# A change to a kernel

A Trainium2 kernel in raw Bass. Each change is traced through the code before it is run; then its result is given, and at the end why.

## The inputs

From the reference program:

~~~python
kernel_name = 'mk_flamingo_gated_d2_seqx_r8_19c38b'
~~~

The reference program's inputs, by name, type and shape:

~~~text
x: float32 [8, 128, 512]
ctx_4096: float32 [8, 128, 512]
mask_1x1xSxS2_ff0: float32 [1, 1, 128, 128]
g_xattn: float32 [2]
g_ffn: float32 [2]
L0_xattn_q_proj_w: float32 [4096, 512]
L0_xattn_k_proj_w: float32 [1024, 512]
L0_xattn_v_proj_w: float32 [1024, 512]
L0_xattn_o_proj_w: float32 [512, 4096]
L0_xattn_q_norm_w: float32 [128]
L0_xattn_k_norm_w: float32 [128]
L0_ffn_up: float32 [16, 32, 128]
L0_ffn_down: float32 [16, 128, 32]
L0_ffn_perm: int32 [512]
L1_xattn_Wt: float32 [128, 128]
L1_xattn_Wp: float32 [128, 128]
L1_xattn_Wg: float32 [128, 128]
L1_xattn_Wz: float32 [128, 16]
L1_xattn_gn_w: float32 [128]
L1_xattn_gn_b: float32 [128]
L1_ffn_gate_w: float32 [8, 512]
L1_ffn_gate_b: float32 [8]
L1_ffn_expert_w: float32 [8, 512, 512]
L1_ffn_expert_b: float32 [8, 512]
~~~

## The kernel

This version passes the check below. Parts that the changes do not touch are left out, as marked.

~~~python
from contextlib import ExitStack
import concourse.bass as bass
from concourse.bass import IndirectOffsetOnAxis
from concourse import mybir
F32 = mybir.dt.float32
F32R = mybir.dt.float32r
I32 = mybir.dt.int32
ALU = mybir.AluOpType
ACT = mybir.ActivationFunctionType
LN_EXP_SET = "natural_log_exp_and_others"
AX_X = mybir.AxisListType.X
P = 128
B = 8
HB = B // 2
D = 512
KT = D // P
# ... lines 17 to 20 left out
E = 8
# ... lines 22 to 32 left out
SLOTS = 6
# ... lines 34 to 36 left out
QTOK = 2 * P
HALVES = ((0, HB), (HB, B))
THIRDS = ((0, HB), (HB, HB + 2), (HB + 2, B))
# ... lines 40 to 46 left out
def newton_rsqrt(eng, sem, count, half, seed, tmp, out, three_halves):
# ... lines 48 to 51 left out
    eng.tensor_tensor(tmp, three_halves[:, 0:tmp.shape[1]], tmp, ALU.subtract).then_inc(sem, 1)
# ... lines 53 to 58 left out
def updates_with_stats(dve, s, update, updated, bn_done, mv_done, xval_done, groups):
    for lo, hi in groups:
        for i in range(lo, hi + 2):
            if i < hi:
                update(i).then_inc(updated, 1)
            if lo + 1 <= i <= hi:
                dve.wait_ge(updated, i)
                dve.bn_stats(s.bn[:, i - 1, :], s.x[:, i - 1, :]).then_inc(bn_done, 1)
            if i >= lo + 2:
                dve.wait_ge(bn_done, i - 1)
                dve.bn_aggr(s.mv[:, i - 2, :], s.bn[:, i - 2, :]).then_inc(mv_done, 1)
        layernorm_var(dve, s, mv_done, hi, slice(lo, hi)).then_inc(xval_done, 1)
# ... lines 71 to 73 left out
def layernorm_var(dve, s, step, count, cols):
    dve.wait_ge(step, count)
    return dve.tensor_scalar(s.xval[:, cols], s.mv[:, cols, 1], EPS, 0.5, ALU.add, ALU.mult)
# ... lines 77 to 81 left out
    def sem(self, name):
        self.sems.append(self.nc.alloc_semaphore(name))
        return self.sems[-1]
# ... lines 85 to 87 left out
def project_kv(nc, d, s):
    with ExitStack() as ctx:
# ... lines 90 to 135 left out
        kv_ps = s.ps[0:3]
        kT_ps = s.ps[3:5]
        xT_ps = s.ps[5:7]
# ... lines 139 to 144 left out
        def _(sp):
# ... lines 146 to 149 left out
            for dst, src in ((s.ident[:, :], d.ident), (qw[:, :], d.qw), (kw[:, :], d.kw),
# ... lines 151 to 154 left out
            for dst, src in ((s.up[:, :, :], d.up), (s.down[:, :], d.down), (s.perm_col[:, :], d.perm_col),
                             (s.wt[:, :], d.wt), (s.wzT[:, :], d.wzT), (s.wgT[:, :], d.wgT), (s.wpT[:, :], d.wpT),
                             (s.group_mean[:, :], d.group_mean), (s.gn_w[:, :], d.gn_w), (s.gn_b[:, :], d.gn_b)):
# ... lines 158 to 227 left out
        def _(pool):
            pool.memset(s.c15[:, :], 1.5).then_inc(s.c15_set, 1)
            pool.wait_ge(s.c15_set, 1)
            for i in range(NK):
                pool.wait_ge(sumsq_done, i + 1)
                reached(pool, rstd_done, i)
                pool.tensor_scalar(val[:, i % 2, :], ss[:, i % 2, :], 0.5 / P, 0.5 * EPS, ALU.mult, ALU.add)\
# ... lines 235 to 244 left out
        def _(dve):
            dve.memset(s.eps[:, :], EPS).then_inc(s.eps_set, 1)
            def split_w(w, kts):
                for kt in kts:
# ... lines 249 to 256 left out
                    dve.tensor_tensor(w_lo[:, w % 2, kt, :], w_raw[:, w % 2, kt, :],
                                      w_hi[:, w % 2, kt, :].bitcast(F32), ALU.subtract).then_inc(w_lo_done, 1)
            for kt in range(KT):
                split_w(0, [kt])
                dve.wait_ge(ctx_hi_done, kt + 1)
                dve.tensor_tensor(ctx_lo[:, kt, 0:HALF], ctx_raw[:, kt, 0:HALF], ctx_hi[:, kt, 0:HALF].bitcast(F32),
                                  ALU.subtract).then_inc(ctx_lo_done, 1)
            dve.wait_ge(small_ld, 16 * 5)
            dve.tensor_tensor(qkw[:, :], qw[:, :], kw[:, :], ALU.mult).then_inc(qkw_done, 1)
            for kt in range(KT):
                dve.wait_ge(ctx_hi_done, KT + kt + 1)
                dve.tensor_tensor(ctx_lo[:, kt, HALF:T], ctx_raw[:, kt, HALF:T], ctx_hi[:, kt, HALF:T].bitcast(F32),
                                  ALU.subtract).then_inc(ctx_lo_done, 1)
            dve.wait_ge(qkw_done, 1)
            for i in range(NU):
# ... lines 272 to 294 left out
                if i == HB + B:
                    dve.wait_ge(stats_step, 2 * B)
                    dve.tensor_scalar(xval[:, :], mv[:, :, 1], EPS, 0.5, ALU.add, ALU.mult).then_inc(xval_done, 1)
                if XT0 - 1 <= i < XT0 - 1 + B:
# ... lines 299 to 301 left out
                    dve.tensor_scalar(xln[:, n % 2, :], s.x[:, n, :], mv[:, n, 0:1], xrstd[:, n:n + 1],
                                      ALU.subtract, ALU.mult).then_inc(xln_done, 1)
                if XT0 <= i < XT0 + B:
                    n = i - XT0
                    dve.wait_ge(xT_hi_done, n + 1)
                    dve.tensor_tensor(s.xT_lo[:, :, n * P:(n + 1) * P], blocks(xT_ps[n % 2][:, :]),
                                      s.xT_hi[:, :, n * P:(n + 1) * P].bitcast(F32), ALU.subtract)\
                        .then_inc(xT_lo_done, 1)
        @block.tensor
        def _(pe):
            for i in range(NU):
# ... lines 313 to 318 left out
                tok = slice(b * P, (b + 1) * P)
                for kt in range(KT):
# ... lines 321 to 324 left out
                    hi, lo = w_hi[:, w % 2, kt, :], w_lo[:, w % 2, kt, :]
                    pe.matmul(kv_ps[i % 3][:, :], ctx_hi[:, kt, tok], hi, start=(kt == 0), stop=False)
                    pe.matmul(kv_ps[i % 3][:, :], ctx_lo[:, kt, tok], hi, start=False, stop=False)
                    last = pe.matmul(kv_ps[i % 3][:, :], ctx_hi[:, kt, tok], lo, start=False, stop=(kt == KT - 1))
                last.then_inc(kv_done, 1)
                if 2 <= i < NK + 2:
# ... lines 331 to 335 left out
                    for h in range(HG):
                        last = pe.transpose(kT_ps[n % 2][:, h * P:(h + 1) * P], k_sb[:, n % 2, h * P:(h + 1) * P],
                                            s.ident[:, :])
                    last.then_inc(kT_done, 1)
                if XT0 <= i < XT0 + B:
# ... lines 341 to 343 left out
                    for kt in range(KT):
                        last = pe.transpose(xT_ps[n % 2][:, kt * P:(kt + 1) * P], xln[:, n % 2, kt * P:(kt + 1) * P],
                                            s.ident[:, :])
# ... lines 347 to 349 left out
def attention(nc, d, s, block):
    with ExitStack() as ctx:
# ... lines 352 to 404 left out
        xT_ps, z_ps = [s.ps[i] for i in (0, 1, 4, 5)], [s.ps[i] for i in (0, 3, 0, 1)]
        def after(u, b, g, last):
            return isinstance(g, int) and g == G - 1 and b == last
        q_ps, o_ps = s.ps[0:2], s.ps[2:4]
        ss_ps, s_ps, pT_ps, oT_ps = s.ps[4], s.ps[5], s.ps[6], s.ps[7]
# ... lines 410 to 430 left out
        LN2_LAST = {HB - 1: slice(0, HB), HB + 1: slice(HB, HB + 2), B - 1: slice(HB + 2, B)}
        C45 = LN2_LAST[HB + 1]
        def unit_of(b):
            return b // HB, b % HB, slice(b // HB * HALF, (b // HB + 1) * HALF)
        @block.sync
        def _(sp):
# ... lines 437 to 469 left out
            for dst, src in ((s.gate_w[:, :, :], d.gate_w), (s.gate_b[:, :], d.gate_b), (s.eid[:, :], d.eid),
# ... lines 471 to 481 left out
        def _(act):
# ... lines 483 to 563 left out
            def copy_z(*bs):
                for n in bs:
# ... lines 566 to 579 left out
        def _(pool):
            def v_split(u, b, g, odd):
                pool.wait_ge(v_hi_done, u + 1)
                pool.tensor_tensor(v_lo[:, b % 4, :], v_raw[:, b, :], v_hi[:, b % 4, :].bitcast(F32), ALU.subtract)\
# ... lines 584 to 588 left out
            def wq_split(kt):
                def stage(u, b, g, odd):
# ... lines 591 to 593 left out
                    pool.tensor_tensor(wq_lo[odd][:, kt, :], wq_raw[:, kt, :], wq_hi[odd][:, kt, :].bitcast(F32),
                                       ALU.subtract).then_inc(wq_lo_done, 1)
                return stage
            def wo_split(h):
                def stage(u, b, g, odd):
# ... lines 599 to 601 left out
                    pool.tensor_tensor(wo_lo[odd][:, h, :], wo_raw[:, h, :], wo_hi[odd][:, h, :].bitcast(F32),
                                       ALU.subtract).then_inc(wo_lo_done, 1)
# ... lines 604 to 614 left out
            def normalise_x(n):
                pool.tensor_scalar(xln2[:, n, :], s.x[:, n, :], mv[:, n, 0:1], s.xrstd[:, n:n + 1],
                                   ALU.subtract, ALU.mult).then_inc(xln_done[0], 1)
# ... lines 618 to 638 left out
        def _(dve):
            dve.memset(qeps[:, :], P * EPS).then_inc(qeps_set, 1)
            dve.memset(s.ones[:, :], 1.0).then_inc(s.ones_set, 1)
# ... lines 642 to 644 left out
            dve.tensor_copy(s.ones_r[:, :], s.ones[:, :]).then_inc(s.ones_set, 1)
            for k in range(EXTRA):
                dve.memset(s.steps[:, k:k + 1], float(P * (k + 1))).then_inc(s.ones_set, 1)
            dve.tensor_reduce(same[:, :], s.ident[:, :].rearrange("p (q t) -> p t q", t=ROWS), axis=AX_X, op=ALU.add)\
# ... lines 649 to 652 left out
            def oT_split(u, b, g, odd):
                dve.wait_ge(oT_hi_done, u + 1)
                dve.tensor_tensor(oT_lo[:, :], oT_ps[:, :], oT_hi[:, :].bitcast(F32), ALU.subtract)\
                    .then_inc(oT_lo_done, 1)
            def mask_max(u, b, g, odd):
# ... lines 658 to 662 left out
                for h in range(HG):
                    cols = slice(h * P, (h + 1) * P)
                    last = dve.scalar_tensor_tensor(out=p_sb[:, b % 2, cols], in0=s_ps[:, cols],
                                                    scalar=rstd[:, c, h * HB + bb:h * HB + bb + 1], in1=mask[:, :],
                                                    op0=ALU.mult, op1=ALU.add)
# ... lines 668 to 671 left out
            def pick_sums(u, b, g, odd):
# ... lines 673 to 682 left out
                dve.tensor_reduce(ss[:, c, :], picked[:, :, :], axis=AX_X, op=ALU.add).then_inc(sumsq_done, 1)
            def q_half(u, b, g, odd):
# ... lines 685 to 689 left out
                dve.tensor_scalar(val[:, c, :], ss[:, c, :], 0.5, 0.5 * P * EPS, ALU.mult, ALU.add).then_inc(half_done, 1)
# ... lines 691 to 694 left out
            def pT_split(u, b, g, odd):
                dve.wait_ge(pT_hi_done, u + 1)
                dve.tensor_tensor(pT_lo[:, :], pT_ps[:, :], pT_hi[:, :].bitcast(F32), ALU.subtract)\
                    .then_inc(pT_lo_done, 1)
            def accumulate(u, b, g, odd):
                dve.wait_ge(o_done, u + 1)
                reached(dve, acc_done, u)
                dve.scalar_tensor_tensor(out=s.x[:, b, :], in0=o_ps[b % 2][:, :], scalar=s.tgates[:, 0:1],
                                         in1=s.x[:, b, :], op0=ALU.mult, op1=ALU.add).then_inc(acc_done, 1)
# ... lines 704 to 709 left out
            def split_bias(u, b, g, odd):
                if isinstance(g, int) and g == 0 and b == B - 1:
                    dve.wait_ge(s.exp_b_split, 1)
                    dve.tensor_tensor(s.exp_b_lo[:, :], s.exp_b[:, :], s.exp_b_hi[:, :].bitcast(F32), ALU.subtract)\
# ... lines 714 to 720 left out
            def normalise_ln2(u, b, g, odd):
                if after(u, b, g, HB - 1):
# ... lines 723 to 725 left out
                    for n in (2, 3):
                        dve.tensor_scalar(xln2[:, n, :], s.x[:, n, :], mv[:, n, 0:1], s.xrstd[:, n:n + 1],
                                          ALU.subtract, ALU.mult).then_inc(xln_done[1], 1)
            def normalise_ln2_45(u, b, g, odd):
                if after(u, b, g, HB + 1):
                    dve.wait_ge(xrstd_done, 2)
                    for n in (HB, HB + 1):
                        dve.tensor_scalar(xln2[:, n, :], s.x[:, n, :], mv[:, n, 0:1], s.xrstd[:, n:n + 1],
                                          ALU.subtract, ALU.mult).then_inc(xln_done[1], 1)
# ... lines 735 to 743 left out
        def _(pe):
# ... lines 745 to 754 left out
            def q_proj(u, b, g, odd):
# ... lines 756 to 758 left out
                head = slice(h * P, (h + 1) * P)
                for kt in range(KT):
                    if b == 0 and not (isinstance(g, int) and g == 0):
                        pe.wait_ge(wq_lo_done, 4 * g - 3 + kt)
                    hi, lo = wq_hi[odd][:, kt, head], wq_lo[odd][:, kt, head]
                    xh, xl = s.xT_hi[:, kt, toks], s.xT_lo[:, kt, toks]
                    pe.matmul(q_ps[b % 2][:, :], hi, xh, start=(kt == 0), stop=False)
                    pe.matmul(q_ps[b % 2][:, :], hi, xl, start=False, stop=False)
                    last = pe.matmul(q_ps[b % 2][:, :], lo, xh, start=False, stop=(kt == KT - 1))
                last.then_inc(q_done, 1)
            def sum_squares(u, b, g, odd):
# ... lines 770 to 775 left out
                for q in range(P // ROWS):
                    last = pe.matmul(ss_ps[q * ROWS:(q + 1) * ROWS, :], s.ones[:, 0:ROWS], heads[:, :, :, q, :],
                                     start=True, stop=True)
                last.then_inc(ss_done, 1)
            def p_transpose(u, b, g, odd):
                pe.wait_ge(p_done, u + 1)
                reached(pe, pT_lo_done, u)
                for h in range(HG):
                    last = pe.transpose(pT_ps[:, h * P:(h + 1) * P], p_sb[:, b % 2, h * P:(h + 1) * P],
                                        s.ident[:, :])
# ... lines 786 to 808 left out
            def transpose_x(u, b, g, odd):
                if after(u, b, g, HB - 1):
# ... lines 811 to 815 left out
                    for n in range(HB):
                        pe.wait_ge(xln_done[n // 2], n % 2 + 1)
                        for kt in range(KT):
                            last = pe.transpose(xT_ps[n][:, kt * P:(kt + 1) * P], xln2[:, n, kt * P:(kt + 1) * P],
                                                s.ident[:, :])
                        last.then_inc(xT_done, 1)
            def transpose_x45(u, b, g, odd):
                if after(u, b, g, HB + 1):
                    pe.wait_ge(xT_copied[1], 3)
                    pe.wait_ge(xT_copied[0], 1)
                    for n in (HB, HB + 1):
                        pe.wait_ge(xln_done[1], n - 1)
                        for kt in range(KT):
                            last = pe.transpose(xT_ps[n - 2][:, kt * P:(kt + 1) * P], xln2[:, n, kt * P:(kt + 1) * P],
                                                s.ident[:, :])
# ... lines 831 to 852 left out
                [(scores, 0), (sum_squares, 4), (z01, 0), (p_transpose, -1), (z2, -1), (transpose_x45, -4), (o_proj, -2),
                 (transpose_x, -4), (values, -1), (z3, -1)])
def middle(nc, d, s, block):
    with ExitStack() as ctx:
        m = Mem(nc, ctx)
        mv, xval, xseed, xtmp, xrstd = s.mv, s.xval, s.xseed, s.xtmp, s.xrstd
        xshift = m.sb("xshift3", [P, B])
        hid, xln2 = s.hid, s.hid
        xT, yU, xg, yT = s.xT2, s.yU, s.xg, s.yT
        mT = s.mT
        zbn = m.sb("zbn", [P, B, 6])
        xln3, negm, yvar, yu = (m.sb(n, [P, B]) for n in ("xln3_ln", "neg_mean3", "yvar", "yu"))
        dev = m.sb("dev", [P, B])
        ctx_res, xln, prod = s.ctx_res, s.xln3, s.prod
        row, att, yval = m.sb("att_row", [P, B]), m.sb("att", [P, B]), m.sb("yval", [P, B])
        yln, yseed, ytmp, yrstd = (m.sb(n, [P, B]) for n in ("yln", "yseed", "ytmp", "yrstd"))
        xval_done, xln_ln, xseed_done = s.xval2_done, s.xln2_ln, s.xseed2_done
        newton, xrstd_done = s.xnewton2, s.xrstd2_done
        xln_done, xT_done, xT_copied = s.xln2_done, s.xT2_done, s.xT2_copied
        ctx_nat_ld = s.ctx_nat_ld
        xT_stored = [m.sem(f"xT2_stored{c}") for c in range(3)]
        gathered = [m.sem(f"xg_gathered{n}") for n in range(3 * KT)]
# ... lines 875 to 884 stand in the diff
        bn_done, mv_done = m.sem("bn3_done"), m.sem("mv3_done")
        xln3_ln, xseed3_done, xrstd3_done = m.sem("xln3_ln"), m.sem("xseed3_done"), m.sem("xrstd3_done")
        newton4, negm_done = m.sem("newton_y"), m.sem("neg_mean3_done")
        newton3, xshift3_done, xln3_done = m.sem("newton3"), m.sem("xshift3_done"), m.sem("xln3_done")
        p_done, row_done, att_done = m.sem("pp_done"), m.sem("row_done"), m.sem("att_done")
        att_step, yval_done = m.sem("att_step"), m.sem("yval_done")
        yln_done, yseed_done, yrstd_done = m.sem("yln_done"), m.sem("yseed_done"), m.sem("yrstd_done")
        res_done, ctx_scaled, centred = m.sem("res_done"), m.sem("ctx_scaled"), m.sem("centred")
        s.res_done, s.centred, s.row_done, s.p_done, s.att_done = res_done, centred, row_done, p_done, att_done
        s.g_copied3, s.yrstd_done, s.xln3_done = g_copied, yrstd_done, xln3_done
        xT_ps, z_ps = {6: s.ps[0], 7: s.ps[1]}, {4: s.ps[6], 5: s.ps[7], 6: s.ps[2], 7: s.ps[3]}
        up_ps = [s.pairs[i] for i in (3, 2, 1)]
        yT_ps, g_ps = s.ps[0:2], s.ps[6:8]
        y_ps, p_ps, sm_ps = [s.ps[i] for i in (0, 2, 3)], [s.ps[i] for i in (4, 5, 0, 2)], s.ps[1]
# ... lines 899 to 904 stand in the diff
            q, jt = divmod(k - KT, KT)
            return jt, slice(HALF + q * QTOK, HALF + (q + 1) * QTOK)
        def hidden(k, j):
            if k < KT:
                return hid[:, 4 * (k % 2) + 2 * j:4 * (k % 2) + 2 * j + 2, :]
            return hid[:, 2 * (k % 4):2 * (k % 4) + 2, :].rearrange("p a (c n) -> p (a c) n", n=QTOK)[:, 2 * j:2 * j + 2, :]
        def hidden_free(k):
            return 0 if k < 2 else k - 1 if k < KT else (k - KT) // 2 + 3 if k < 2 * KT else k - 3
        @block.sync
        def _(sp):
            for pair in range(HB):
                c = (0, 0, 1, 2)[pair]
                by_act, by_dve = ((2, 0), (3, 1), (4, 2), (0, 4))[pair]
                reached(sp, xT_copied[1], by_act)
                reached(sp, xT_copied[0], by_dve)
                lo = THIRDS[c][0] * P
# ... lines 921 to 930 stand in the diff
            for e in (4, 5, 0, 1, 2, 3):
                sp.dma_start(s.exp_w[:, e, :, :], d.exp_w[e]).then_inc(s.exp_ld[e // 2], 16)
        @block.scalar
        def _(act):
            def copy_z(b):
                act.wait_ge(z_done, b + 1)
                act.activation(s.z[:, b, :], z_ps[b][:, :], ACT.Copy).then_inc(z_copied[1], 1)
            copy_z(4)
            copy_z(5)
            act.wait_ge(xval_done, 3)
            act.activation(xtmp[:, C67], xval[:, C67], ACT.Ln, scale=2.0).then_inc(xln_ln, 1)
            act.wait_ge(xln_ln, 3)
            act.activation(xseed[:, C67], xtmp[:, C67], ACT.Exp, scale=-0.5).then_inc(xseed_done, 1)
            copy_z(6)
            def copy_g(b):
                act.wait_ge(g_done, b + 1)
                act.activation(s.g[:, b, :], g_ps[b % 2][:, :], ACT.Copy).then_inc(g_copied, 1)
            def seed3(c):
                cols = slice(*THIRDS[c])
                act.wait_ge(mv_done, THIRDS[c][1])
                reached(act, xrstd3_done, c)
# ... lines 952 to 960 stand in the diff
            act.preload_act_table(ACT.Gelu)
            for k in range(PACKS):
                toks = pack(k)[1]
                if k < 2:
                    act.wait_ge(xT_done, HB + 2 + 2 * k)
                reached(act, down_done, hidden_free(k))
                for j in range(2):
                    act.wait_ge(up_done, 4 * k + 2 * j + 2)
                    act.activation(hidden(k, j), up_ps[(2 * k + j) % 3][:, :, 0:toks.stop - toks.start], ACT.Gelu)\
                        .then_inc(gelu_done, 1)
            act.preload_act_table_set(LN_EXP_SET)
            def centre(*bs):
# ... lines 973 to 992 stand in the diff
            act.activation(yseed[:, :], yln[:, :], ACT.Exp, scale=-0.5).then_inc(yseed_done, 1)
        @block.gpsimd
        def _(pool):
            def scale_ctx(bs):
                for b in bs:
                    pool.tensor_scalar(ctx_res[:, b, :], s.ctx_nat[:, b, :], s.tgates[:, 1:2], s.tb[:, 0:1],
                                       ALU.mult, ALU.add).then_inc(ctx_scaled, 1)
            def scatter(c, jt):
                lo, hi = THIRDS[c]
                pool.wait_ge(yT_copied, c * KT + jt + 1)
                pool.indirect_dma_start(out=d.yT_scr[c],
                                        out_offset=IndirectOffsetOnAxis(ap=s.perm_col[:, jt:jt + 1], axis=0),
                                        in_=yT[:, jt, lo * P:hi * P], in_offset=None).then_inc(scattered[c], 16)
            def rstd3(c):
                cols = slice(*THIRDS[c])
                pool.wait_ge(xseed3_done, c + 1)
                pool.wait_ge(xval3_done, c + 1)
                newton_rsqrt(pool, newton3, 3 * c, xval[:, cols], xseed[:, cols], xtmp[:, cols], xrstd[:, cols],
                             s.c15).then_inc(xrstd3_done, 1)
                pool.wait_ge(xrstd3_done, c + 1)
                pool.wait_ge(negm_done, c + 1)
                pool.tensor_tensor(xshift[:, cols], negm[:, cols], xrstd[:, cols], ALU.mult).then_inc(xshift3_done, 1)
            def add_ctx(*bs):
                for b in bs:
                    pool.wait_ge(ctx_scaled, b + 1)
                    pool.wait_ge(x_done, b + 1)
                    pool.tensor_tensor(ctx_res[:, b, :], s.x[:, b, :], ctx_res[:, b, :], ALU.add).then_inc(res_done, 1)
            def gather(c):
                lo, hi = THIRDS[c]
                pool.wait_ge(xT_stored[c], 16 * (hi - lo) // 2)
                for jt in range(KT):
                    pool.indirect_dma_start(out=xg[:, jt, lo * P:hi * P], out_offset=None, in_=d.xT_scr[c],
# ... lines 1025 to 1029 left out
            pool.wait_ge(col_step, 2)
# ... lines 1031 to 1050 left out
        def _(dve):
# ... lines 1052 to 1054 left out
            def normalise2(b):
                dve.tensor_scalar(xln2[:, b, :], s.x[:, b, :], mv[:, b, 0:1], xrstd[:, b:b + 1],
                                  ALU.subtract, ALU.mult).then_inc(xln_done[1], 1)
# ... lines 1058 to 1060 left out
            def z_stats(b):
# ... lines 1062 to 1064 left out
                dve.bn_aggr(s.zmv[:, b, :], zbn[:, b, :]).then_inc(zmv_done, 1)
            dve.tensor_tensor(s.tw[:, :], s.gn_w[:, :], s.tgates[:, 1:2], ALU.mult).then_inc(col_step, 1)
            dve.tensor_tensor(s.tb[:, :], s.gn_b[:, :], s.tgates[:, 1:2], ALU.mult).then_inc(col_step, 1)
# ... lines 1068 to 1072 left out
            normalise2(7)
            copy_z(7)
            copy_xT(6)
            copy_xT(7)
            z_stats(0)
            for k in range(PACKS):
                jt, toks = pack(k)
                dve.wait_ge(down_done, k + 1)
                dve.tensor_copy(yT[:, jt, toks], yT_ps[k % 2][:, 0:toks.stop - toks.start]).then_inc(yT_copied, 1)
                if k < B - 1:
                    z_stats(k + 1)
            def update_x(b):
                dve.wait_ge(y_done, b + 1)
                return dve.scalar_tensor_tensor(out=s.x[:, b, :], in0=y_ps[b % 3][:, :], scalar=s.tgates[:, 2:3],
                                                in1=s.x[:, b, :], op0=ALU.mult, op1=ALU.add)
            def negate_mean(c):
                cols = slice(*THIRDS[c])
                dve.tensor_scalar(negm[:, cols], mv[:, cols, 0], -1.0, None, ALU.mult).then_inc(negm_done, 1)
            def product(b):
                dve.wait_ge(p_done, b + 1)
                reached(dve, row_done, b - 1)
                dve.wait_ge(g_copied, b + 1)
# ... lines 1095 to 1123 stand in the diff
                product(b)
            dve.wait_ge(att_done, 1)
            dve.wait_ge(gvar_copied, 1)
            dve.tensor_tensor(yu[:, :], att_ps[:, 0:B], s.gvar[:, :], ALU.mult).then_inc(att_step, 1)
            dve.wait_ge(att_step, 1)
            dve.tensor_tensor(yvar[:, :], att_ps[:, 0:B], yu[:, :], ALU.mult).then_inc(att_step, 1)
            dve.tensor_scalar(att[:, :], att_ps[:, 0:B], 16.0, s.tw[:, 0:1], ALU.mult, ALU.mult).then_inc(att_step, 1)
            dve.wait_ge(att_step, 2)
            dve.tensor_scalar(yval[:, :], yvar[:, :], EPS, 0.5, ALU.add, ALU.mult).then_inc(yval_done, 1)
            dve.wait_ge(yseed_done, 1)
            dve.wait_ge(yval_done, 1)
            newton_rsqrt(dve, newton4, 0, yval[:, :], yseed[:, :], ytmp[:, :], yrstd[:, :], s.c15).then_inc(yrstd_done, 1)
            dve.wait_ge(yrstd_done, 1)
            dve.wait_ge(att_step, 3)
            dve.tensor_tensor(s.a_col[:, :], att[:, :], yrstd[:, :], ALU.mult).then_inc(s.a_done, 1)
        @block.tensor
        def _(pe):
            def z_product(b):
                pe.matmul(z_ps[b][:, :], mT[:, :], s.ctx_nat[:, b, :], start=True, stop=True).then_inc(z_done, 1)
            def g_product(b):
# ... lines 1144 to 1150 stand in the diff
                                        yU[:, kt, b * P:(b + 1) * P], s.ident[:, :])
                last.then_inc(y_done, 1)
            def p_product(b):
                pe.wait_ge(xln3_done, b + 1)
                if b in (2, 3):
                    pe.wait_ge(x_done, b + 5)
                reached(pe, row_done, b - 3)
                pe.matmul(p_ps[b % 4][:, :], s.wpT[:, :], xln[:, b % HB, :], start=True, stop=True)\
                    .then_inc(p_done, 1)
            pe.wait_ge(s.pT_lo_done, UNITS)
            z_product(4)
            pe.wait_ge(s.oT_lo_done, UNITS)
            z_product(5)
            pe.wait_ge(s.acc_done, UNITS)
            z_product(6)
            z_product(7)
            def transpose_x(b):
                pe.wait_ge(xln_done[1], b - 1)
                pe.wait_ge(s.z_copied[1], b - 3)
                for kt in range(KT):
                    last = pe.transpose(xT_ps[b][:, kt * P:(kt + 1) * P], xln2[:, b, kt * P:(kt + 1) * P], s.ident[:, :])
                last.then_inc(xT_done, 1)
            def up(k):
                jt, toks = pack(k)
                pe.wait_ge(gathered[jt if k < KT else k], 16)
                for i in range(HG):
# ... lines 1177 to 1186 left out
                    rows = slice(FD * i, FD * (i + 1))
                    pe.matmul(up_ps[(2 * k + i // 2) % 3][:, i % 2, 0:toks.stop - toks.start], s.up[rows, jt, :],
                              xg[rows, jt, toks], start=True, stop=True).then_inc(up_done, 1)
            def down(k):
                jt, toks = pack(k)
                pe.wait_ge(gelu_done, 2 * (k + 1))
                reached(pe, yT_copied, k - 1)
                if k < 2:
                    pe.wait_ge(xT_copied[0], k + 3)
                for i in range(HG):
                    hh = HG * jt + i
                    last = pe.matmul(yT_ps[k % 2][FD * i:FD * (i + 1), 0:toks.stop - toks.start],
                                     s.down[:, hh * FD:(hh + 1) * FD], hidden(k, i // 2)[:, i % 2, :],
                                     start=True, stop=True)
                last.then_inc(down_done, 1)
            up(0)
            transpose_x(6)
            transpose_x(7)
            for k in range(1, PACKS):
                up(k)
                down(k - 1)
            down(PACKS - 1)
# ... lines 1209 to 1234 stand in the diff
                p_product(b)
            pe.wait_ge(row_done, B)
            pe.matmul(att_ps[:, 0:B], s.group_mean[:, :], row[:, :], start=True, stop=True).then_inc(att_done, 1)
def experts(nc, d, s, block):
    with ExitStack() as ctx:
        m = Mem(nc, ctx)
        mv, xval, xrow = s.mv, s.xval, s.xrow
        xseed, xtmp, xln4 = m.sb("xseed4", [P, B]), m.sb("xtmp4", [P, B]), m.sb("xln4_ln", [P, B])
        logit, top = m.sb("logit", [P, B, E]), m.sb("top", [P, B])
        cand, first = m.sb("cand", [P, B, E]), m.sb("first", [P, B])
        hot, hot_sum = m.sb("hot", [P, B, E]), m.sb("hot_sum", [P, 2, E])
        place, pos = m.sb("place", [P, B, E]), m.sb("pos", [P, B])
        pos_i = m.sb("pos_i", [P, B], I32)
        fuller, tiles = m.sb("fuller", [P, E, EXTRA]), m.sb("tiles", [P, E])
        below, end = m.sb("below", [P, E, E]), m.sb("end", [P, E])
        past, begin = m.sb("past", [P, EXTRA, E]), m.sb("begin", [P, EXTRA])
        tile_e, tile_row = m.sb("tile_e", [P, EXTRA]), m.sb("tile_row", [P, EXTRA])
        tile_i, row_i = m.sb("tile_i", [P, EXTRA], I32), m.sb("row_i", [P, EXTRA], I32)
        x3T, gateT = s.x3T, m.sb("gateT", [P, 2, HALF])
        xs, xn, xsT_hi, xsT_lo = s.xs, s.xn, s.xsT_hi, s.xsT_lo
        x3_done, bn_done, mv_done = m.sem("x3_done"), m.sem("bn4_done"), m.sem("mv4_done")
        gateT_done, gateT_copied = m.sem("gateT_done"), m.sem("gateT_copied")
# ... lines 1257 to 1263 left out
        scattered, xs_ld = m.sem("scattered"), [m.sem(f"xs_ld{i}") for i in range(SLOTS)]
# ... lines 1265 to 1270 left out
        x3T_ps, logit_ps = [s.ps[i] for i in (2, 3, 4, 5)], (s.ps[1], s.ps[0])
        gateT_ps = rank_ps = s.ps[6:8]
        xsT_ps, y_ps = [s.ps[i] for i in (4, 5)], [s.ps[i] for i in (0, 2, 3)]
        count_ps = s.ps[1]
        warm_ps = s.ps[6]
# ... lines 1276 to 1284 left out
        def _(sp):
# ... lines 1286 to 1288 left out
            sp.wait_ge(scattered, 16 * B)
# ... lines 1290 to 1304 left out
        def _(act):
            def seed(c):
                cols = slice(c * HB, (c + 1) * HB)
                act.wait_ge(mv_done, HB * (c + 1))
# ... lines 1309 to 1353 left out
        def _(pool):
            def rstd(c):
                cols = slice(c * HB, (c + 1) * HB)
# ... lines 1357 to 1360 left out
            def scatter(c):
                pool.wait_ge(xshift_done, c + 1)
                pool.wait_ge(pos_done, c + 1)
                for b in range(c * HB, (c + 1) * HB):
                    pool.indirect_dma_start(out=d.sorted_rows, out_offset=IndirectOffsetOnAxis(ap=pos_i[:, b:b + 1], axis=0),
                                            in_=xrow[:, b, :], in_offset=None).then_inc(scattered, 16)
# ... lines 1367 to 1381 left out
        def _(dve):
            over = lambda ap, n=HB: ap.unsqueeze(1).to_broadcast([P, n, E])
            def update(b):
                dve.wait_ge(s.res_done, b + 1)
                dve.scalar_tensor_tensor(out=xrow[:, b, 0:D], in0=s.z[:, b, :], scalar=s.a_col[:, b:b + 1],
                                         in1=s.ctx_res[:, b, :], op0=ALU.mult, op1=ALU.add).then_inc(x3_done, 1)
            def stats(b):
                dve.wait_ge(x3_done, b + 1)
                dve.bn_stats(s.bn[:, b, :], xrow[:, b, 0:D]).then_inc(bn_done, 1)
            def aggregate(b):
                dve.wait_ge(bn_done, b + 1)
                dve.bn_aggr(mv[:, b, :], s.bn[:, b, :]).then_inc(mv_done, 1)
            def shift(c):
                dve.wait_ge(xrstd_done, c + 1)
                cols = slice(c * HB, (c + 1) * HB)
                dve.scalar_tensor_tensor(out=xrow[:, cols, SHIFT], in0=mv[:, cols, 0], scalar=-1.0, in1=xrow[:, cols, RSTD],
                                         op0=ALU.mult, op1=ALU.mult).then_inc(xshift_done, 1)
            def choose(c):
                cols, n = slice(c * HB, (c + 1) * HB), 5 * c
# ... lines 1401 to 1405 left out
                dve.tensor_tensor(logit[:, cols, :], logit[:, cols, :], over(s.gate_b[:, :]), ALU.add).then_inc(gate_step, 1)
# ... lines 1407 to 1412 left out
                dve.scalar_tensor_tensor(out=cand[:, cols, :], in0=cand[:, cols, :], scalar=float(E),
                                         in1=over(s.eid[:, :]), op0=ALU.mult, op1=ALU.add).then_inc(gate_step, 1)
# ... lines 1415 to 1420 left out
                dve.tensor_reduce(hot_sum[:, c, :], hot[:, cols, :].rearrange("p b e -> p e b"), axis=AX_X, op=ALU.add)\
                    .then_inc(hot_summed, 1)
            def position(c):
                cols = slice(c * HB, (c + 1) * HB)
                dve.wait_ge(rank_done, c + 1)
                dve.tensor_tensor(place[:, cols, :], rank_ps[c][:, 0:HB * E].rearrange("p (b e) -> p b e", b=HB),
                                  over(s.base[:, :]), ALU.add).then_inc(place_step, 1)
# ... lines 1428 to 1430 left out
                dve.tensor_reduce(pos[:, cols], place[:, cols, :], axis=AX_X, op=ALU.add).then_inc(pos_summed, 1)
                dve.wait_ge(pos_summed, c + 1)
                dve.tensor_copy(pos_i[:, cols], pos[:, cols]).then_inc(pos_done, 1)
            def half_var(c):
                dve.wait_ge(mv_done, HB * (c + 1))
                dve.tensor_scalar(xval[:, c * HB:(c + 1) * HB], mv[:, c * HB:(c + 1) * HB, 1], EPS, 0.5, ALU.add, ALU.mult)\
                    .then_inc(xval_done, 1)
            def list_tiles():
# ... lines 1439 to 1442 left out
                dve.tensor_reduce(tiles[:, :], fuller[:, :, :], axis=AX_X, op=ALU.add).then_inc(list_step, 1)
# ... lines 1444 to 1447 left out
                dve.tensor_reduce(end[:, :], below[:, :, :], axis=AX_X, op=ALU.add).then_inc(list_step, 1)
# ... lines 1449 to 1452 left out
                dve.tensor_reduce(tile_e[:, :], past[:, :, 0:E - 1], axis=AX_X, op=ALU.add).then_inc(list_step, 1)
# ... lines 1454 to 1456 left out
                dve.tensor_reduce(begin[:, :], past[:, :, 0:E - 1], axis=AX_X, op=ALU.add).then_inc(list_step, 1)
                dve.tensor_copy(tile_i[:, :], tile_e[:, :]).then_inc(tile_done, 1)
                dve.scalar_tensor_tensor(out=tile_row[:, :], in0=tile_e[:, :], scalar=float(T), in1=s.extra_row[:, :],
                                         op0=ALU.mult, op1=ALU.add).then_inc(list_step, 1)
                dve.wait_ge(list_step, 9)
                dve.scalar_tensor_tensor(out=tile_row[:, :], in0=begin[:, :], scalar=-float(P), in1=tile_row[:, :],
                                         op0=ALU.mult, op1=ALU.add).then_inc(list_step, 1)
                dve.wait_ge(list_step, 10)
                dve.tensor_copy(row_i[:, :], tile_row[:, :]).then_inc(tile_done, 1)
            def split_w(n):
                e = ORDER[n]
                for kt in range(KT):
                    dve.wait_ge(w_hi_done, KT * n + kt + 1)
                    dve.tensor_tensor(s.ew_lo[:, e, kt, :], s.exp_w[:, e, kt, :], s.ew_hi[:, e, kt, :].bitcast(F32),
                                      ALU.subtract).then_inc(w_lo_done, 1)
# ... lines 1472 to 1511 left out
            def split_x(t):
                dve.wait_ge(xsT_hi_done, t + 1)
                dve.tensor_tensor(xsT_lo[:, t % 2, :], xsT_ps[t % 2][:, :], xsT_hi[:, t % 2, :].bitcast(F32),
                                  ALU.subtract).then_inc(xsT_lo_done, 1)
            def add_y(t):
                slot = t % SLOTS
                dve.wait_ge(y_done, t + 1)
                dve.scalar_tensor_tensor(out=xs[:, slot, 0:D], in0=y_ps[t % 3][:, :], scalar=s.tgates[:, 3:4],
                                         in1=xs[:, slot, 0:D], op0=ALU.mult, op1=ALU.add).then_inc(res_done, 1)
# ... lines 1521 to 1525 left out
        def _(pe):
            def transpose_x3(b):
                pe.wait_ge(x3_done, b + 1)
                reached(pe, x3T_copied, b - 3)
                for kt in range(KT):
                    last = pe.transpose(x3T_ps[b % 4][:, kt * P:(kt + 1) * P], xrow[:, b, kt * P:(kt + 1) * P], s.ident[:, :])
                last.then_inc(x3T_done, 1)
                keep_warm(2)
            def keep_warm(n):
                for i in range(n):
                    pe.matmul(logit_ps[1][:, 0:P], s.ident[:, :], s.g[:, 0, 0:P], start=True, stop=True)
# ... lines 1537 to 1561 left out
            def ranks(c):
                pe.wait_ge(hot_done, c + 1)
                cols = lambda k: slice(k * E, HB * E)
                of = lambda n: hot[:, c * HB:c * HB + n, :].rearrange("p b e -> p (b e)")
                pe.matmul(rank_ps[c][:, cols(0)], s.rows_before[:, :], of(HB), start=True, stop=False)
                for k in range(1, HB):
                    last = pe.matmul(rank_ps[c][:, cols(k)], s.ones[:, :], of(HB - k), start=False, stop=(c == 0 and k == HB - 1))
                if c:
                    last = pe.matmul(rank_ps[c][:, cols(0)], s.ones[:, :], hot_sum[:, 0, :].unsqueeze(1).to_broadcast([P, HB, E]),
# ... lines 1571 to 1576 left out
            pe.matmul(count_ps[:, 0:E], s.ones[:, :], hot_sum[:, 0, :], start=True, stop=False)
            pe.matmul(count_ps[:, 0:E], s.ones[:, :], hot_sum[:, 1, :], start=False, stop=True).then_inc(count_done, 1)
# ... lines 1579 to 1585 left out
            def transpose_tile(t):
                pe.wait_ge(xn_done, t + 1)
                reached(pe, xsT_lo_done, t - 1)
                for kt in range(KT):
                    last = pe.transpose(xsT_ps[t % 2][:, kt * P:(kt + 1) * P], xn[:, t % 2, kt * P:(kt + 1) * P], s.ident[:, :])
                last.then_inc(xsT_done, 1)
            def multiply(t):
# ... lines 1593 to 1604 left out
                for kt in range(KT):
                    if t < E:
                        pe.wait_ge(w_lo_done, KT * t + kt + 1)
                    cols = slice(kt * P, (kt + 1) * P)
# ... lines 1609 to 1615 left out
def flamingo(nc, a, out):
# ... lines 1617 to 1622 left out
    d.ident, d.qw, d.kw, d.mask = a["ident"], a["q_norm"], a["k_norm"], a["mask"]
# ... lines 1624 to 1627 left out
    d.wt, d.wzT, d.wgT, d.wpT = a["wt"], a["wzT"], a["wgT"], a["wpT"]
    d.group_mean, d.gn_w, d.gn_b = a["group_mean"], a["gn_w"], a["gn_b"]
    d.gate_w, d.gate_b = a["gate_w_l"], a["gate_b"].to_broadcast([P, E])
# ... lines 1631 to 1637 left out
    d.xT_scr = [nc.dram_tensor(f"xT_scr{c}", (D, (hi - lo) * P), F32, kind="Internal").ap()
                for c, (lo, hi) in enumerate(THIRDS)]
    d.yT_scr = [nc.dram_tensor(f"yT_scr{c}", (D, (hi - lo) * P), F32, kind="Internal").ap()
                for c, (lo, hi) in enumerate(THIRDS)]
# ... lines 1642 to 1645 left out
    with ExitStack() as ctx:
# ... lines 1647 to 1649 left out
        s.ps = [s.pairs[i // 2][:, i % 2, :] for i in range(8)]
# ... lines 1651 to 1659 left out
        s.xT2 = s.yU = s.at("xT2", [P, KT, T], 112)
# ... lines 1661 to 1664 left out
        s.ident = m.sb("ident_sb", [P, P])
# ... lines 1666 to 1670 left out
        s.wt, s.wzT, s.wgT, s.mT = (m.sb(n, [P, P]) for n in ("wt", "wzT", "wgT", "mT"))
        s.wpT, s.group_mean, s.perm_col = m.sb("wpT", [P, P]), m.sb("group_mean", [P, P]), m.sb("perm_col", [P, KT], I32)
        s.up, s.down = m.sb("up", [P, KT, P]), m.sb("down", [P, D])
        s.gn_w, s.gn_b, s.tw, s.tb = (m.sb(n, [P, 1]) for n in ("gn_w", "gn_b", "tw", "tb"))
        s.zmv, s.gmean, s.gvar = m.sb("zmv", [P, B, 2]), m.sb("gmean", [P, B]), m.sb("gvar", [P, B])
        s.nmean, s.a_col = m.sb("nmean", [P, B]), m.sb("a_col", [P, B])
        s.gate_w, s.gate_c, s.gate_b = m.sb("gate_w", [P, KT, E]), m.sb("gate_c", [P, KT, P // KT]), m.sb("gate_b", [P, E])
# ... lines 1678 to 1681 left out
        s.ones, s.steps, s.fold = m.sb("ones", [P, P]), m.sb("steps", [P, EXTRA]), m.sb("fold", [P, E])
# ... lines 1683 to 1687 left out
        s.filled, s.ones_set, s.exp_b_ld = m.sem("filled"), m.sem("ones_set"), m.sem("exp_b_ld")
# ... lines 1689 to 1714 left out
def kernel(**inputs):
# ... lines 1716 to 1723 left out
    arrays = {
# ... lines 1725 to 1741 left out
        "wgT": i["L1_xattn_Wg"].T,
# ... lines 1743 to 1749 left out
        "ident": np.eye(P, dtype=np.float32),
# ... lines 1751 to 1756 left out
        "rows_before": np.triu(np.ones((P, P), np.float32), 1),
        "upto": np.tril(np.ones((E, E), np.float32)).reshape(1, E, E),
        "group_mean": np.kron(np.eye(8), np.full((16, 16), 1 / 16)).astype(np.float32),
# ... lines 1760 to 1768 left out
~~~

## The check

Each version is built for the chip and then run in the instruction-level simulator with its race detector on. The run must end, and the outputs must be finite and agree with the reference within bounds. A version can fail by a data race, a semaphore race, a deadlock, NaN or inf, wrong values, a read of memory that it has not written, or a refusal by the build. The simulator fills memory that was never written with NaN and refuses most reads of bytes that still belong to an earlier tile.

## Change 1, to the kernel above

~~~diff
--- before.py
+++ after.py
@@ -875,10 +875,11 @@
         up_done, gelu_done, down_done = m.sem("up_done"), m.sem("gelu_done"), m.sem("down_done")
         yT_copied = m.sem("yT_copied")
         scattered = [m.sem(f"yT_scattered{c}") for c in range(3)]
-        yU_ld = [m.sem(f"yU_ld{i}") for i in range(3)]
+        yU_ld = [m.sem(f"yU_ld{i}") for i in range(B // 2)]
         z_done, z_copied = s.z_done, s.z_copied
         g_done, g_copied = m.sem("g_done"), m.sem("g_copied")
         zbn_done, zmv_done, gmean_done = m.sem("zbn_done"), m.sem("zmv_done"), m.sem("gmean_done")
+        gsum_done = m.sem("gsum_done")
         dev_step, gvar_done, gvar_copied = m.sem("dev_step"), m.sem("gvar_done"), m.sem("gvar_copied")
         col_step = m.sem("col_step")
         y_done, x_done, xval3_done = m.sem("y_done"), m.sem("x2_done"), m.sem("xval3_done")
@@ -899,6 +900,7 @@
         att_ps = s.ps[6]
         PACKS = 3 * KT
         C67 = slice(HB + 2, B)
+        WARM = 12
         def pack(k):
             if k < KT:
                 return k, slice(0, HALF)
@@ -921,10 +923,14 @@
                 tok = slice(pair * QTOK, (pair + 1) * QTOK)
                 sp.dma_start(d.xT_scr[c][:, tok.start - lo:tok.stop - lo].rearrange("(k p) n -> p k n", p=P),
                              xT[:, :, tok]).then_inc(xT_stored[c], 16)
-            for c, (lo, hi) in enumerate(THIRDS):
-                sp.wait_ge(scattered[c], 16 * KT)
-                sp.dma_start(yU[:, :, lo * P:hi * P], d.yT_scr[c].rearrange("(k p) n -> p k n", p=P))\
-                    .then_inc(yU_ld[c], 16)
+            for i in range(B // 2):
+                c = max(i - 1, 0)
+                if i != 1:
+                    sp.wait_ge(scattered[c], 16 * KT)
+                lo = THIRDS[c][0] * P
+                tok = slice(i * QTOK, (i + 1) * QTOK)
+                sp.dma_start(yU[:, :, tok], d.yT_scr[c][:, tok.start - lo:tok.stop - lo].rearrange("(k p) n -> p k n", p=P))\
+                    .then_inc(yU_ld[i], 16)
             for e in (6, 7):
                 sp.dma_start(s.exp_w[:, e, :, :], d.exp_w[e]).then_inc(s.exp_ld[e // 2], 16)
             sp.wait_ge(y_done, B)
@@ -952,9 +958,9 @@
                 act.activation(xln3[:, cols], mv[:, cols, 1], ACT.Ln, bias=s.eps[:, 0:1]).then_inc(xln3_ln, 1)
                 act.wait_ge(xln3_ln, c + 1)
                 act.activation(xseed[:, cols], xln3[:, cols], ACT.Exp, scale=-0.5).then_inc(xseed3_done, 1)
-            def normalise3(c):
-                act.wait_ge(xshift3_done, c + 1)
-                for b in range(*THIRDS[c]):
+            def normalise3(*bs):
+                for b in bs:
+                    act.wait_ge(xshift3_done, 1 if b < HB else b // 2)
                     reached(act, p_done, b - HB + 1)
                     act.activation(xln[:, b % HB, :], s.x[:, b, :], ACT.Identity, bias=xshift[:, b:b + 1],
                                    scale=xrstd[:, b:b + 1]).then_inc(xln3_done, 1)
@@ -973,20 +979,24 @@
                 act.wait_ge(col_step, 3)
                 for b in bs:
                     act.activation(s.z[:, b, :], s.z[:, b, :], ACT.Identity, bias=s.nmean[:, b:b + 1]).then_inc(centred, 1)
-            for b in range(5):
-                copy_g(b)
+            copy_g(0)
+            copy_g(1)
+            centre(0, 1)
+            copy_g(2)
+            centre(2, 3, 4, 5)
+            copy_g(3)
+            copy_g(4)
             seed3(0)
             copy_g(5)
+            normalise3(0, 1)
+            seed3(1)
+            normalise3(2, 3)
             copy_g(6)
-            normalise3(0)
-            seed3(1)
-            centre(0, 1)
-            normalise3(1)
+            seed3(2)
+            normalise3(4)
             copy_g(7)
-            seed3(2)
-            centre(2)
-            normalise3(2)
-            centre(3, 4, 5, 6, 7)
+            normalise3(5, 6, 7)
+            centre(6, 7)
             act.wait_ge(att_step, 2)
             act.activation(yln[:, :], yvar[:, :], ACT.Ln, bias=s.eps[:, 0:1]).then_inc(yln_done, 1)
             act.wait_ge(yln_done, 1)
@@ -1095,29 +1105,26 @@
                 dve.tensor_tensor_reduce(out=prod[:, b % 2, :], in0=p_ps[b % 4][:, :], in1=s.g[:, b, :],
                                          scale=1.0, scalar=0.0, op0=ALU.mult, op1=ALU.add,
                                          accum_out=row[:, b:b + 1]).then_inc(row_done, 1)
-            updates_with_stats(dve, s, update_x, x_done, bn_done, mv_done, xval3_done, THIRDS[:1])
-            negate_mean(0)
             dve.wait_ge(gmean_done, 1)
+            dve.tensor_copy(s.gmean[:, :], sm_ps[:, 0:B]).then_inc(dev_step, 1)
+            dve.wait_ge(zmv_done, B)
+            dve.wait_ge(dev_step, 1)
+            dve.tensor_scalar(s.nmean[:, :], s.gmean[:, :], -1.0, None, ALU.mult).then_inc(col_step, 1)
+            dve.tensor_tensor(dev[:, :], s.zmv[:, :, 0], s.gmean[:, :], ALU.subtract).then_inc(dev_step, 1)
+            dve.wait_ge(dev_step, 2)
+            dve.tensor_tensor(dev[:, :], dev[:, :], dev[:, :], ALU.mult).then_inc(dev_step, 1)
+            dve.wait_ge(dev_step, 3)
+            dve.tensor_tensor(dev[:, :], dev[:, :], s.zmv[:, :, 1], ALU.add).then_inc(dev_step, 1)
+            dve.wait_ge(gsum_done, 1)
             dve.wait_ge(s.gate_ld, 16 * GATE_LOADS)
             dve.wait_ge(s.ones_set, 4 + EXTRA)
             dve.scalar_tensor_tensor(out=s.gate_c[:, :, 0:E], in0=sm_ps[:, 320:320 + E].unsqueeze(1).to_broadcast([P, KT, E]),
                                      scalar=-1.0 / D, in1=s.gate_w[:, :, :], op0=ALU.mult, op1=ALU.add)\
                 .then_inc(s.gate_centred, 1)
-            dve.tensor_copy(s.gmean[:, :], sm_ps[:, 0:B]).then_inc(dev_step, 1)
-            dve.wait_ge(zmv_done, B)
-            dve.wait_ge(dev_step, 1)
-            dve.tensor_tensor(dev[:, :], s.zmv[:, :, 0], s.gmean[:, :], ALU.subtract).then_inc(dev_step, 1)
-            dve.tensor_scalar(s.nmean[:, :], s.gmean[:, :], -1.0, None, ALU.mult).then_inc(col_step, 1)
-            dve.wait_ge(dev_step, 2)
-            dve.tensor_tensor(dev[:, :], dev[:, :], dev[:, :], ALU.mult).then_inc(dev_step, 1)
-            dve.wait_ge(dev_step, 3)
-            dve.tensor_tensor(dev[:, :], dev[:, :], s.zmv[:, :, 1], ALU.add).then_inc(dev_step, 1)
-            updates_with_stats(dve, s, update_x, x_done, bn_done, mv_done, xval3_done, THIRDS[1:2])
-            negate_mean(1)
-            product(0)
-            updates_with_stats(dve, s, update_x, x_done, bn_done, mv_done, xval3_done, THIRDS[2:3])
-            negate_mean(2)
-            for b in range(1, B):
+            for c in range(3):
+                updates_with_stats(dve, s, update_x, x_done, bn_done, mv_done, xval3_done, THIRDS[c:c + 1])
+                negate_mean(c)
+            for b in range(B):
                 if b == B - 2:
                     dve.wait_ge(gvar_done, 1)
                     dve.tensor_scalar(s.gvar[:, :], sm_ps[:, 256:256 + B], 256.0, None, ALU.mult).then_inc(gvar_copied, 1)
@@ -1144,7 +1151,7 @@
                 reached(pe, g_copied, b - 1)
                 pe.matmul(g_ps[b % 2][:, :], s.wgT[:, :], s.ctx_nat[:, b, :], start=True, stop=True).then_inc(g_done, 1)
             def transpose_y(b):
-                pe.wait_ge(yU_ld[0 if b < HB else b // 2 - 1], 16)
+                pe.wait_ge(yU_ld[b // 2], 16)
                 reached(pe, x_done, b - 2)
                 for kt in range(KT):
                     last = pe.transpose(y_ps[b % 3][:, kt * P:(kt + 1) * P],
@@ -1209,26 +1216,30 @@
             for b in range(2):
                 g_product(b)
             pe.wait_ge(yT_copied, PACKS)
-            for b in range(HB):
-                transpose_y(b)
             pe.wait_ge(zmv_done, B)
             pe.wait_ge(s.gate_ld, 16 * GATE_LOADS)
             pe.wait_ge(s.ones_set, 4)
+            pe.matmul(sm_ps[:, 0:B], s.group_mean[:, :], s.zmv[:, :, 0], start=True, stop=True).then_inc(gmean_done, 1)
             for kt in range(KT):
-                pe.matmul(sm_ps[:, 320:320 + E], s.ones[:, :], s.gate_w[:, kt, 0:E], start=(kt == 0), stop=(kt == KT - 1))
-            pe.matmul(sm_ps[:, 0:B], s.group_mean[:, :], s.zmv[:, :, 0], start=True, stop=True).then_inc(gmean_done, 1)
-            for b in range(2, 6):
-                g_product(b)
+                last = pe.matmul(sm_ps[:, 320:320 + E], s.ones[:, :], s.gate_w[:, kt, 0:E], start=(kt == 0), stop=(kt == KT - 1))
+            last.then_inc(gsum_done, 1)
+            g_product(2)
+            for i in range(WARM):
+                pe.matmul(s.ps[4][:, 0:P], s.ident[:, :], s.z[:, 0, 0:P], start=True, stop=True)
+            for b in range(HB):
+                transpose_y(b)
+            g_product(3)
             transpose_y(4)
             transpose_y(5)
+            g_product(4)
+            g_product(5)
+            transpose_y(6)
+            transpose_y(7)
             g_product(6)
             p_product(0)
-            transpose_y(6)
-            transpose_y(7)
             g_product(7)
-            p_product(1)
-            p_product(2)
-            p_product(3)
+            for b in range(1, HB):
+                p_product(b)
             pe.wait_ge(dev_step, 4)
             pe.matmul(sm_ps[:, 256:256 + B], s.group_mean[:, :], dev[:, :], start=True, stop=True).then_inc(gvar_done, 1)
             for b in range(HB, B):
~~~

### Trace

1. The diff, hunk by hunk.
 - `yU_ld` grows from 3 to 4 semaphores; `gsum_done` and `WARM = 12` are new names.
 - sync: the yU reload becomes four 256-column DMAs, one per `yU_ld[i]`.
 - scalar: `normalise3` takes block numbers. `copy_g`, `centre`, `seed3` and `normalise3` are re-ordered, with `centre(0, 1)` now right after `copy_g(1)`.
 - vector: the mean and deviation work moves ahead of all `update_x`. The `gate_c` read of `sm_ps[:, 320:328]` now waits `gsum_done`. Products run after all three groups.
 - tensor: `transpose_y` waits `yU_ld[b // 2]`. The `gmean` matmul precedes the four gate-sum matmuls, and twelve warm matmuls into `s.ps[4]` read `s.z[:, 0, 0:P]`. The later order of g, y and p products changes.

2. The yU loads. THIRDS = (0,4), (4,6), (6,8). For i=0: c=0, columns 0:256, wait on `scattered[0]` at 64. For i=1: c=0, no wait, columns 256:512. The same queue has already passed the wait of i=0, and that wait covers all of `yT_scr[0]`. For i=2: c=1, lo=512, local columns 0:256. For i=3: c=2, lo=768, local 0:256. Each semaphore receives one increment of 16. `transpose_y(b)` reads block b, inside pair b//2, and waits that pair's 16. Sizes and waits agree.

3. Could the new order deadlock? PE issues g_product(0) and (1), then the gmean matmul, gate sums and g_product(2), which needs one `g_copied`. ACT does copy_g(0) and copy_g(1), then centre(0,1) waits col_step 3. DVE gives that after `gmean_done` and `zmv_done`, neither of which needs ACT's later work. Middle: g_product(5) wants g_copied 4, and copy_g(3) comes before seed3(0), so that is met. seed3(0) wants mv_done 4, from y_done 1..4, issued before g_product(3). copy_g(5) wants g_done 6, which PE issues after transposes 4 and 5; these need x_done 3 and 4 at most. seed3(1) wants mv_done 6, served by those transposes. Transposes 6 and 7 come before g_product(6), which wants g_copied 5.

4. The end of that chain. seed3(2) wants mv_done 8, met by transposes 6 and 7. normalise3(4) wants p_done 1, and p_product(0) is issued before g_product(7), itself wanting g_copied 6. normalise3(5) wants p_done 2, issued after g_product(7). p_product(2) and (3) want x_done 7 and 8, whose transposes are past. p_product(4) wants row_done 1, and DVE's product(0) needs only p_done 1 and g_copied 1. Before product(6), DVE waits gvar_done, issued before p_product(4). No cycle appears.

5. `normalise3` waits. Blocks 0..3 wait 1, blocks 4 and 5 wait 2, and blocks 6 and 7 wait 3. `xshift3_done` is raised once per third after its `xrstd`, so the counts match the groups.

6. Bank 1, `sm_ps = s.ps[1]`. PE now issues `pe.matmul(sm_ps[:, 0:B], ...).then_inc(gmean_done, 1)` and, right behind it, four matmuls into `sm_ps[:, 320:320 + E]`, the last raising `gsum_done`. DVE does `dve.wait_ge(gmean_done, 1)`, then `dve.tensor_copy(s.gmean[:, :], sm_ps[:, 0:B])`. Is there anything that keeps the copy away from the gate-sum matmuls? The columns 0:8 and 320:328 are disjoint, so no byte is shared. Bank and partitions are the same, however. DVE waits `gsum_done` only later, before `gate_c`, and PE waits on nothing from DVE between the two matmul groups. Formerly the gate sums came first and `gmean_done` was raised after them in PE order, which the Trainium skill's TensorE page says is also completion order. That protection is gone.

7. The Trainium skill's PSUM page says that a TensorE write and a VectorE read of one bank and quadrant at once raise PSUM_COLLISION, even at disjoint columns, and that a guard by bank is required. So step 6 leaves an unordered pair: the DVE read of bank 1 and the PE writes to bank 1. fp32 gate matmuls follow immediately, so the overlap is near in time too.

8. Do the gate sums damage the gmean values? Each `start=True` clears bits, not data, and the gmean group is already complete, so the values hold.

9. Warm matmuls: the output in bank 4. It was last read by Gelu through pair 2. `down(PACKS - 1)` waited `gelu_done` 24, so those reads are over. p_product(0) later writes bank 4 from PE itself with start=True. The output is safe.

10. Warm matmuls: the input `s.z[:, 0, 0:P]`. Its copy was finished by `zmv_done` 8. But ACT's `centre(0, 1)` rewrites `s.z[:, 0, :]` in place after `col_step` 3. Does that write wait for the warm reads, or they for it? `col_step` 3 comes from `nmean` on DVE, whose PE wait is `gmean_done`, issued before the warm loop. copy_g(1) waits g_done 2, also earlier. The warm loop's nearest wait is g_product(2)'s `reached(pe, g_copied, 1)`, met by copy_g(0), before the centring. No `centred` wait stands on PE there. A PE read and an ACT write of the same SBUF bytes are unordered. The product is thrown away, yet the accesses still conflict.

11. Remaining places. `dev` and `nmean` both read `s.gmean` after dev_step 1, and the in-place `dev` steps wait 2 and 3. `gvar` in bank 1 starts after dev_step 4, behind the gmean copy. It is also after the `gate_c` read, since p_product(2) waits x_done 7 and DVE reaches that update later than `gate_c`.

12. Weighing. Numbers, addresses and progress hold. Two pairs are left open on every schedule: the gmean copy against the gate-sum writes in bank 1, and the warm reads of `s.z` block 0 against `centre(0, 1)`. Both are unordered accesses of the data-race kind, so the race detector is expected to stop the version before its output matters.

Verdict before the run: it fails with a data race (chance of passing: 5 in 100).

### Result

The version failed with a data race.

~~~text
PsumBankConflict: PSUM bank conflict (core 0): DVE READ(banks0) and the earlier PE WRITE(banks0) both use PSUM bank 1, partitions 0-31, and nothing orders them: the earlier instruction is PE instruction #2928 and engine DVE is only synchronized with PE instructions through #2924.
Prior Instruction I-7816 :  PE Matmult out=[dt.float32@banks0_set+832:[[1024, 128], [1, 8]]] in=[dt.float32@gate_w_set+24:[[32, 128], [1, 8]], dt.float32@ones_set:[[128, 128], [1, 128]]] start_tensor_calc=False stop_tensor_calc=True tile_size=(128, 128) tile_position=(0, 0)  update:S[gsum_done]++1
Current Instruction I-7505 : DVE TensorCopy wait:S[gmean_done]>=1 out=[dt.float32@gmean_set:[[8, 128], [1, 8]]] in=[dt.float32@banks0_set+512:[[1024, 128], [1, 8]]]  update:S[dev_step]++1
~~~

## Why change 1 failed

Another version passed the same check. Against the failing version:

~~~diff
--- before.py
+++ after.py
@@ -879,7 +879,6 @@
         z_done, z_copied = s.z_done, s.z_copied
         g_done, g_copied = m.sem("g_done"), m.sem("g_copied")
         zbn_done, zmv_done, gmean_done = m.sem("zbn_done"), m.sem("zmv_done"), m.sem("gmean_done")
-        gsum_done = m.sem("gsum_done")
         dev_step, gvar_done, gvar_copied = m.sem("dev_step"), m.sem("gvar_done"), m.sem("gvar_copied")
         col_step = m.sem("col_step")
         y_done, x_done, xval3_done = m.sem("y_done"), m.sem("x2_done"), m.sem("xval3_done")
@@ -1115,7 +1114,6 @@
             dve.tensor_tensor(dev[:, :], dev[:, :], dev[:, :], ALU.mult).then_inc(dev_step, 1)
             dve.wait_ge(dev_step, 3)
             dve.tensor_tensor(dev[:, :], dev[:, :], s.zmv[:, :, 1], ALU.add).then_inc(dev_step, 1)
-            dve.wait_ge(gsum_done, 1)
             dve.wait_ge(s.gate_ld, 16 * GATE_LOADS)
             dve.wait_ge(s.ones_set, 4 + EXTRA)
             dve.scalar_tensor_tensor(out=s.gate_c[:, :, 0:E], in0=sm_ps[:, 320:320 + E].unsqueeze(1).to_broadcast([P, KT, E]),
@@ -1219,13 +1217,12 @@
             pe.wait_ge(zmv_done, B)
             pe.wait_ge(s.gate_ld, 16 * GATE_LOADS)
             pe.wait_ge(s.ones_set, 4)
+            for kt in range(KT):
+                pe.matmul(sm_ps[:, 320:320 + E], s.ones[:, :], s.gate_w[:, kt, 0:E], start=(kt == 0), stop=(kt == KT - 1))
             pe.matmul(sm_ps[:, 0:B], s.group_mean[:, :], s.zmv[:, :, 0], start=True, stop=True).then_inc(gmean_done, 1)
-            for kt in range(KT):
-                last = pe.matmul(sm_ps[:, 320:320 + E], s.ones[:, :], s.gate_w[:, kt, 0:E], start=(kt == 0), stop=(kt == KT - 1))
-            last.then_inc(gsum_done, 1)
             g_product(2)
             for i in range(WARM):
-                pe.matmul(s.ps[4][:, 0:P], s.ident[:, :], s.z[:, 0, 0:P], start=True, stop=True)
+                pe.matmul(s.ps[4][:, 0:P], s.ident[:, :], s.wgT[:, :], start=True, stop=True)
             for b in range(HB):
                 transpose_y(b)
             g_product(3)
~~~

The tensor queue issues the `gmean` matmul into `sm_ps[:, 0:B]` with `.then_inc(gmean_done, 1)`. The four gate-sum matmuls into `sm_ps[:, 320:320 + E]` follow at once, and only the last raises `gsum_done`. DVE waits `gmean_done` and runs `dve.tensor_copy(s.gmean[:, :], sm_ps[:, 0:B])`, while its `gsum_done` wait comes later. Both uses lie in `s.ps[1]`, on all 128 partitions.

The message fits. The write is at `banks0_set+832`, which is 512 + 320, and its input `gate_w_set+24` is the slice of kt = 3, so this is the fourth gate matmul. It is PE #2928, four after #2924, through which DVE is synchronized. The columns are disjoint, but the checker objects to the bank.

The kernel before the change issued the gate sums first and raised `gmean_done` on the matmul behind them. The repair restores that order. By the skill's TensorE page, matmuls complete in program order, so `gmean_done` covers all five writes, and the removed `gsum_done` wait is not needed for `gate_c`. This is a cure.

A chip would be exposed too (not run): the skill's PSUM page says a TensorE write and a VectorE read of one bank and quadrant at once raise PSUM_COLLISION, even at disjoint columns, and colliding reads mostly return wrong data.

The trace in hindsight. The forecast was right. Steps 6 and 7 decided it, naming the copy, the gate-sum writes and bank 1, as the message does.

Step 3 is loose in one count: transposes 4 and 5 "need x_done 3 and 4 at most". The code has `reached(pe, x_done, b - 2)`, so the values are 2 and 3, which lie within that bound; the deadlock finding stands. The body of `reached` is left out, so the counts in steps 3, 4 and 10 rest on its usual meaning.

Step 10's second pair, warm reads of `s.z[:, 0, 0:P]` against `centre(0, 1)`, is not named by the message. The printed waits leave it open, so it is a likely second fault. The passing version does not have it, since its warm matmuls read `s.wgT[:, :]`.

To carry over. When a change moves a semaphore increment ahead of other matmuls into the same PSUM bank, check that the reader woken by it is ordered against those later writes, even if they use other columns. For added dummy matmuls, check their input operands against in-place writers as well as their output bank.
